# A change to a kernel

A Trainium2 kernel in raw Bass. Each change is traced through the code before it is run; then its result is given, and at the end why.

## The inputs

From the reference program:

~~~python
kernel_name = 'mk_perceiver_d1_seqx_r4_c18f9a'
~~~

The reference program's inputs, by name, type and shape:

~~~text
x: float32 [32, 64, 256]
ctx_1024: float32 [32, 1601, 256]
L0_xattn_W_Q: float32 [256, 256]
L0_xattn_b_Q: float32 [256]
L0_xattn_W_K: float32 [256, 256]
L0_xattn_b_K: float32 [256]
L0_xattn_W_V: float32 [256, 256]
L0_xattn_b_V: float32 [256]
L0_xattn_W_O: float32 [256, 256]
L0_xattn_b_O: float32 [256]
L0_attn_Win: float32 [256, 1024]
L0_attn_bin: float32 [1024]
L0_attn_Wx: float32 [512, 48]
L0_attn_bx: float32 [48]
L0_attn_Wdt: float32 [16, 512]
L0_attn_bdt: float32 [512]
L0_attn_A_log: float32 [512, 16]
L0_attn_Dp: float32 [512]
L0_attn_Wout: float32 [512, 256]
L0_attn_bout: float32 [256]
L0_ffn_router_w: float32 [8, 256]
L0_ffn_router_b: float32 [8]
L0_ffn_w1: float32 [8, 1024, 256]
L0_ffn_b1: float32 [8, 1024]
L0_ffn_w2: float32 [8, 256, 1024]
L0_ffn_b2: float32 [8, 256]
~~~

## The kernel

This version passes the check below. Parts that the changes do not touch are left out, as marked.

~~~python
import concourse.bass as bass
from concourse import mybir
from contextlib import ExitStack
F32 = mybir.dt.float32
F32R = mybir.dt.float32r
ACT = mybir.ActivationFunctionType
ALU = mybir.AluOpType
AX = mybir.AxisListType.X
P = 128
BATCH, LATENTS, DIM = 32, 64, 256
KEYS = 1601
TOK = BATCH * LATENTS
TT = TOK // P
KD = DIM // P
HEADS, HD = 16, 16
HPM = P // HD
GROUPS, HPG = HEADS // 4, 4
SIDE = HPG * HD
# ... lines 19 to 27 left out
BANK = 512
# ... lines 29 to 33 left out
TILES = [(s, min(P, KEYS - s)) for s in range(0, KEYS, P)]
CHUNK_TILES = [[0, 1, 2], [3, 4, 5], [6, 7, 8], [9, 10, 11, 12]]
CHUNKS = [(tiles[0] * P, min(KEYS, (tiles[-1] + 1) * P) - tiles[0] * P) for tiles in CHUNK_TILES]
LONGEST = 450
NT = len(TILES)
KEYS_EVEN = KEYS + KEYS % 2
VW = HD + 1
# ... lines 41 to 50 left out
def normalize_and_transpose(nc, tag, x_tok, xn, xn_T, ident, sp_start=None, pool_start=None,
                            pe_before=nothing, act_before=nothing, dve_before=nothing, pe_after=nothing,
                            by_steps=False):
    with ExitStack() as ctx:
# ... lines 55 to 99 left out
        def _(pe):
# ... lines 101 to 110 left out
            def after(g):
# ... lines 112 to 114 left out
            for g in range(LN_GROUPS + 1):
# ... lines 116 to 119 left out
                if g > 1:
                    after(g - 2)
            after(LN_GROUPS - 1)
# ... lines 123 to 156 left out
            pool.wait_ge(filled, 1)
            nc.gpsimd.affine_select(out=s.ident[:, :], in_=s.ident[:, :], compare_op=ALU.not_equal, fill=1.0,
                                    base=0, pattern=[[-1, P]], channel_multiplier=1).then_inc(filled, 1)
def project_queries(nc, d, s, xn_T):
    with ExitStack() as ctx:
        wq = ctx.enter_context(nc.sbuf_tensor("wq", [P, KD, DIM], F32))
        wk = ctx.enter_context(nc.sbuf_tensor("wk", [P, KD, DIM], F32))
        wv = ctx.enter_context(nc.sbuf_tensor("wv", [P, KD, DIM], F32))
        bq = ctx.enter_context(nc.sbuf_tensor("bq", [P, KD], F32))
        tile_mask = ctx.enter_context(nc.sbuf_tensor("tile_mask", [P, HPM], F32))
        banks = [ctx.enter_context(nc.psum_tensor(f"q_bank{i}", [P, BANK], F32)) for i in range(4)]
        loaded = ctx.enter_context(nc.semaphore("q_loaded"))
        mask_made = ctx.enter_context(nc.semaphore("mask_made"))
        hi_made = ctx.enter_context(nc.semaphore("weights_hi_made"))
        projected = ctx.enter_context(nc.semaphore("q_projected"))
        copied = ctx.enter_context(nc.semaphore("q_copied"))
        block = ctx.enter_context(nc.Block())
        @block.sync
        def _(sp):
            for dst, src in ((wq, d.W_Q), (wk, d.W_K), (wv, d.W_V)):
                sp.dma_start(dst[:, :, :], src.rearrange("(k p) n -> p k n", p=P)).then_inc(loaded, 16)
            sp.dma_start(bq[:, :], column_tiles(d.b_Q), allow_slow_non_contiguous=True).then_inc(loaded, 16)
            sp.dma_start(s.bk[:, :], column_tiles(d.b_K), allow_slow_non_contiguous=True).then_inc(loaded, 16)
        @block.gpsimd
        def _(pool):
            nc.gpsimd.memset(s.one[:, :], 1.0)
            nc.gpsimd.memset(s.ctx_whole[(len(CHUNKS) - 1) % 2][:, :, CHUNKS[-1][1]:LONGEST], 0.0)
            nc.gpsimd.memset(tile_mask[:, :], 1.0).then_inc(mask_made, 1)
            pool.wait_ge(mask_made, 1)
            nc.gpsimd.affine_select(out=tile_mask[:, :], in_=tile_mask[:, :], compare_op=ALU.is_ge,
                                    fill=0.0, base=0, pattern=[[-HD, HPM]], channel_multiplier=1) \
                .then_inc(mask_made, 1)
            pool.wait_ge(mask_made, 2)
            nc.gpsimd.affine_select(out=tile_mask[:, :], in_=tile_mask[:, :], compare_op=ALU.is_ge,
                                    fill=0.0, base=HD - 1, pattern=[[HD, HPM]], channel_multiplier=-1) \
                .then_inc(mask_made, 1)
            pool.wait_ge(mask_made, 3)
            nc.gpsimd.tensor_tensor(s.head_mask[:, :], tile_mask[:, 0:HPG], tile_mask[:, HPG:HPM], ALU.add) \
                .then_inc(mask_made, 1)
        @block.vector
        def _(dve):
            dve.wait_ge(loaded, 80)
            nc.vector.tensor_copy(s.wk_hi[:, :, :], wk[:, :, :]).then_inc(hi_made, 1)
            nc.vector.tensor_copy(s.wv_hi[:, :, :], wv[:, :, :]).then_inc(hi_made, 1)
            dve.wait_ge(hi_made, 2)
            for lo, whole, hi in ((s.wk_lo, wk, s.wk_hi), (s.wv_lo, wv, s.wv_hi)):
                nc.vector.tensor_tensor(lo[:, :, :], whole[:, :, :], hi[:, :, :].bitcast(F32), ALU.subtract) \
                    .then_inc(hi_made, 1)
            for v in s.values:
                nc.vector.memset(v[:, :, :, HD:VW], 1.0)
        @block.tensor
        def _(pe):
            pe.wait_ge(loaded, 80)
            n = 0
            for m in range(KD):
                for c in range(TOK // BANK):
                    if n >= 4:
                        pe.wait_ge(copied, n - 3)
                    for k in range(KD):
                        last = nc.tensor.matmul(banks[n % 4][:, :], wq[:, k, m * P:(m + 1) * P],
                                                xn_T[:, k, c * BANK:(c + 1) * BANK],
                                                start=(k == 0), stop=(k == KD - 1))
                    last.then_inc(projected, 1)
                    n += 1
        @block.scalar
        def _(act):
            n = 0
            for m in range(KD):
                for c in range(TOK // BANK):
                    act.wait_ge(projected, n + 1)
                    nc.scalar.activation(s.queries[:, m, c * BANK:(c + 1) * BANK], banks[n % 4][:, :],
                                         ACT.Identity, bias=bq[:, m:m + 1]).then_inc(copied, 1)
                    n += 1
PAIRS = [0, 2, 1, 3, 4, 6, 5, 7]
def keys_unit(m, c):
    return [("k", m, c)]
def values_unit(*tiles):
# ... lines 234 to 265 stand in the diff
                     or (UNITS[u][0] == "k" and UNITS[u][2] == c)) for c in range(len(CHUNKS))]
COPIED_KINDS = ("v",)
CREDIT = 2
STORE_CREDIT = 16
def attention(nc, d, s, batches=BATCH):
    with ExitStack() as ctx:
        def sb(name, shape, dt=F32):
            return ctx.enter_context(nc.sbuf_tensor(name, shape, dt))
        def sem(name):
            return ctx.enter_context(nc.semaphore(name))
        ctx_hi = [sb(f"ctx_hi{c}", [P, KD, even(size)], F32R) for c, (_, size) in enumerate(CHUNKS)]
        ctx_lo = [sb(f"ctx_lo{c}", [P, KD, even(size)], F32R) for c, (_, size) in enumerate(CHUNKS)]
        keys_lo = [sb(f"keys_lo{i}", [P, KD, KEYS_EVEN], F32R) for i in range(2)]
        keys_hi = [sb(f"keys_hi{i}", [P, KD, KEYS_EVEN], F32R) for i in range(2)]
        q_part = sb("q_part", [P, KD, LATENTS])
        q_part_hi = sb("q_part_hi", [P, KD, LATENTS], F32R)
        q_part_lo = sb("q_part_lo", [P, KD, LATENTS], F32R)
        q_lo = [sb(f"q_lo{i}", [P, KD, GCOLS], F32R) for i in range(2)]
        q_hi = [sb(f"q_hi{i}", [P, KD, GCOLS], F32R) for i in range(2)]
        max_part = [sb(f"max_part{i}", [P, HEADS // 2, len(CHUNKS)]) for i in range(2)]
        neg_max = sb("neg_max", [P, P])
        own_pair = sb("own_pair", [P, 4])
        shifts = sb("shifts", [P, BANK], F32R)
        ones = sb("ones_row", [P, P], F32R)
        probs = [sb(f"probs{i}", [P, HEADS * LATENTS]) for i in range(2)]
        mixed = [sb(f"mixed{i}", [P, 4 * LATENTS]) for i in range(2)]
        work = [ctx.enter_context(nc.psum_tensor(f"work{i}", [P, BANK], F32)) for i in range(WORK_BANKS)]
        scores = [ctx.enter_context(nc.psum_tensor(f"scores{i}", [P, KD * BANK], F32)) for i in range(2)]
        acc = ctx.enter_context(nc.psum_tensor("acc", [P, BANK], F32))
        ctx_loaded = [sem(f"ctx_loaded{i}") for i in range(2)]
        hi_split = sem("hi_split")
        lo_split = sem("lo_split")
        unit_done = sem("unit_done")
        unit_evacuated = sem("unit_evacuated")
        unit_copied = sem("unit_copied")
        keys_hi_made = sem("keys_hi_made")
        maxima_done = sem("maxima_done")
        q_parted = sem("q_parted")
        q_masked = sem("q_masked")
        scores_ready = sem("scores_ready")
        shift_made = sem("shift_made")
        exp_done = sem("exp_done")
        probs_used = sem("probs_used")
        acc_copied = sem("acc_copied")
        mixed_stored = [sem(f"mixed_stored{i}") for i in range(2)]
        block = ctx.enter_context(nc.Block())
        NC = len(CHUNKS)
        def wait_evacuated(engine, b, u):
            copied = UNITS[u][0] in COPIED_KINDS
            of_engine = [i for i in range(NU) if (UNITS[i][0] in COPIED_KINDS) == copied]
            engine.wait_ge(unit_copied if copied else unit_evacuated, b * len(of_engine) + of_engine.index(u) + 1)
        @block.sync
        def _(sp):
            def load(b):
                for c, (start, size) in enumerate(CHUNKS):
                    g = b * NC + c
                    if not isinstance(b, int) or g >= 2:
                        sp.wait_ge(lo_split, g - 1)
                    sp.dma_start(s.ctx_whole[c % 2][:, :, 0:size],
                                 d.ctx_T[bass.ds(b, 1), :, start:start + size]
                                 .rearrange("a (k p) s -> p (a k) s", p=P)).then_inc(ctx_loaded[c % 2], 16)
            for b in range(batches):
                load(b)
        @block.gpsimd
        def _(pool):
            def mask_queries(b, par, tokens):
                if not isinstance(b, int) or b >= 1:
                    pool.wait_ge(probs_used, (b - 1) * NT + CREDIT)
                    pool.wait_ge(q_masked, b * 2)
                one = s.one[:, :].rearrange("p (a b) -> p a b", a=1).to_broadcast([P, KD, LATENTS])
                nc.gpsimd.tensor_tensor(q_part[:, :, :], tokens, one, ALU.mult)
                nc.gpsimd.tensor_tensor(q_part_hi[:, :, :], tokens, one, ALU.mult).then_inc(q_parted, 1)
                pool.wait_ge(q_parted, b * 2 + 1)
                nc.gpsimd.tensor_tensor(q_part_lo[:, :, :], q_part[:, :, :], q_part_hi[:, :, :].bitcast(F32), ALU.subtract) \
                    .then_inc(q_parted, 1)
                pool.wait_ge(q_parted, b * 2 + 2)
                shape = [P, KD, HPG, LATENTS]
                for part, masked in ((q_part_hi, q_hi), (q_part_lo, q_lo)):
# ... lines 344 to 359 left out
            for c in range(NC):
                split(0, c)
            prepare(0, 0)
            for b in range(1, batches):
                prepare(b, b % 2, more=b + 1 < batches)
        @block.vector
        def _(dve):
            def split(b, c):
                n = even(CHUNKS[c][1])
                dve.wait_ge(ctx_loaded[c % 2], (b * (NC // 2) + c // 2 + 1) * 16)
                if not isinstance(b, int) or b >= 1:
                    dve.wait_ge(unit_done, (b - 1) * NU + LAST_OF_CHUNK[c] + 1)
                nc.vector.tensor_copy(ctx_hi[c][:, :, 0:n], s.ctx_whole[c % 2][:, :, 0:n]) \
                    .then_inc(hi_split, 1)
            def unit(b, par, u):
                bank = work[u % WORK_BANKS]
                if UNITS[u][0] == "k":
                    dve.wait_ge(keys_hi_made, b * len(K_UNITS) + K_UNITS.index(u) + 1)
                else:
                    dve.wait_ge(unit_done, b * NU + u + 1)
                if UNITS[u][0] == "k":
                    _, m, c = UNITS[u]
                    start, n = CHUNKS[c][0], even(CHUNKS[c][1])
                    nc.vector.scalar_tensor_tensor(keys_lo[par][:, m, start:start + n], bank[:, 0:n], s.bk[:, m:m + 1],
                                                   keys_hi[par][:, m, start:start + n].bitcast(F32),
                                                   ALU.add, ALU.subtract).then_inc(unit_evacuated, 1)
                elif UNITS[u][0] == "max":
                    _, pair, c = UNITS[u]
                    nc.vector.reduce_max(max_part[par][:, place(pair), c:c + 1], bank[:, 0:CHUNKS[c][1]], AX) \
                        .then_inc(unit_evacuated, 1)
                    if u == LAST_MAX:
                        wait_evacuated(dve, b, u)
                        nc.vector.tensor_reduce(
                            neg_max[:, :].rearrange("p (h x) -> p h x", h=2)[:, :, 0:4],
                            max_part[par][:, :, :].rearrange("p (h x) c -> p h x c", h=2), AX, ALU.max, negate=True) \
                            .then_inc(maxima_done, 1)
                else:
                    shape = [P, 4, P]
                    nc.vector.tensor_tensor(
                        shifts[:, :].rearrange("p (x q) -> p x q", x=4),
                        bank[:, 0:P].rearrange("p (a q) -> p a q", a=1).to_broadcast(shape),
                        own_pair[:, :].rearrange("p (x a) -> p x a", a=1).to_broadcast(shape), ALU.mult) \
                        .then_inc(unit_evacuated, 1)
            def prepare(b, par, more=True):
                for u in range(NU):
                    if UNITS[u][0] not in COPIED_KINDS:
                        unit(b, par, u)
                    if more and u in LAST_OF_CHUNK:
                        split(b + 1, LAST_OF_CHUNK.index(u))
            nc.vector.memset(acc[:, :], 0.0)
            nc.vector.memset(neg_max[:, :], 0.0)
            nc.vector.tensor_tensor(own_pair[:, :], s.ident[:, 0:4], s.ident[:, SIDE:SIDE + 4], ALU.add)
            nc.vector.tensor_copy(ones[:, :], s.one[:, 0:1].to_broadcast([P, P])).then_inc(shift_made, 1)
            dve.wait_ge(shift_made, 1)
            for c in range(NC):
                split(0, c)
            prepare(0, 0)
            for b in range(1, batches):
                prepare(b, b % 2, more=b + 1 < batches)
        @block.scalar
        def _(act):
            def unit(b, par, u):
                bank = work[u % WORK_BANKS]
                if UNITS[u][0] == "k":
                    _, m, c = UNITS[u]
                    start, n = CHUNKS[c][0], even(CHUNKS[c][1])
                    act.wait_ge(unit_done, b * NU + u + 1)
                    nc.scalar.activation(keys_hi[par][:, m, start:start + n], bank[:, 0:n],
                                         ACT.Identity, bias=s.bk[:, m:m + 1]).then_inc(keys_hi_made, 1)
                elif UNITS[u][0] == "v":
                    tiles = UNITS[u][1]
                    bank_tiles = bank[:, 0:len(tiles) * DIM].rearrange("p (t h e) -> p t h e", t=len(tiles), h=HEADS)
                    rows = min(TILES[t][1] for t in tiles)
                    act.wait_ge(unit_done, b * NU + u + 1)
                    if rows < P:
                        nc.scalar.copy(s.values[par][:, tiles[0], :, 0:HD], bank_tiles[:, 0, :, :])
                        tiles, bank_tiles = tiles[1:], bank_tiles[:, 1:]
# ... lines 437 to 452 stand in the diff
                nc.scalar.copy(mixed[par][:, :], acc[:, par * DIM:(par + 1) * DIM]).then_inc(acc_copied, 1)
                act.wait_ge(acc_copied, b + 1 + CREDIT)
                act.dma_start(d.mixed[bass.ds(b, 1), :, :].rearrange("a p n -> p a n"),
                              mixed[par][:, :].rearrange("p (a n) -> p a n", a=1)).then_inc(mixed_stored[par], 16)
            act.sem_inc(exp_done, CREDIT)
            act.sem_inc(acc_copied, CREDIT)
            for par in range(2):
                act.sem_inc(mixed_stored[par], STORE_CREDIT)
            for u in range(NU):
                unit(0, 0, u)
            for b in range(batches):
                attend(b, b % 2, b + 1 < batches)
            for par in range(2):
                act.wait_ge(mixed_stored[par], 16 * (batches // 2) + STORE_CREDIT)
        @block.tensor
        def _(pe):
            def unit(b, par, u):
                if UNITS[u] is None:
                    return
                kind = UNITS[u][0]
                bank = work[u % WORK_BANKS]
                if not isinstance(b, int) or b * NU + u - WORK_BANKS >= 0:
# ... lines 475 to 481 stand in the diff
                    if m == 0:
                        pe.wait_ge(lo_split, b * NC + c + 1)
                    cols = slice(m * P, (m + 1) * P)
                    parts = [(w, x, k) for w, x in ((s.wk_hi, ctx_hi), (s.wk_hi, ctx_lo), (s.wk_lo, ctx_hi))
                             for k in range(KD)]
                    for i, (w, x, k) in enumerate(parts):
                        last = nc.tensor.matmul(bank[:, 0:n], w[:, k, cols], x[c][:, k, 0:n],
                                                start=(i == 0), stop=(i == len(parts) - 1))
                elif kind == "v":
                    c = CHUNK_OF[UNITS[u][1][0]]
                    for i, t in enumerate(UNITS[u][1]):
                        start, rows = TILES[t]
                        at = start - CHUNKS[c][0]
                        parts = [(x, w, k) for k in range(KD)
                                 for x, w in ((ctx_hi, s.wv_hi), (ctx_hi, s.wv_lo), (ctx_lo, s.wv_hi))]
                        for n, (x, w, k) in enumerate(parts):
                            last = nc.tensor.matmul(bank[0:rows, i * DIM:(i + 1) * DIM],
                                                    x[c][:, k, at:at + rows], w[:, k, :],
                                                    start=(n == 0), stop=(n == len(parts) - 1))
                elif kind == "max":
                    _, pair, c = UNITS[u]
                    start, size = CHUNKS[c]
                    g, at = pair // 2, (pair % 2) * P
                    if pair == PAIRS[0]:
                        pe.wait_ge(q_masked, b * 2 + 2)
                        wait_evacuated(pe, b, UNITS.index(("k", KD - 1, c)))
                    last = nc.tensor.matmul(bank[:, 0:even(size)], q_hi[par][side(g), g // 2, at:at + P],
                                            keys_hi[par][side(g), g // 2, start:start + even(size)],
                                            start=True, stop=True)
                else:
                    pe.wait_ge(maxima_done, b + 1)
                    last = nc.tensor.matmul(bank[:, 0:P], neg_max[:, :], s.ident[:, :], start=True, stop=True)
                last.then_inc(unit_done, 1)
            def score(b, par, t):
                start, rows = TILES[t]
                bank = scores[(par * NT + t) % 2]
                pe.wait_ge(exp_done, b * NT + t + 1)
                if t == 0:
                    wait_evacuated(pe, b, K_UNITS[-1])
                parts = ((keys_hi, q_hi), (keys_lo, q_hi), (keys_hi, q_lo))
                for m in range(KD):
                    for n, (k, q) in enumerate(parts):
                        for g in (2 * m, 2 * m + 1):
                            at = column(g * HPG)
                            last = nc.tensor.matmul(bank[0:rows, at:at + GCOLS], k[par][side(g), m, start:start + rows],
                                                    q[par][side(g), m, :], start=(m == 0 and n == 0), stop=False,
                                                    skip_group_check=True)
                if t == 0:
                    wait_evacuated(pe, b, ROW)
                for h in range(2):
                    last = nc.tensor.matmul(bank[0:rows, h * BANK:(h + 1) * BANK], ones[side(h), 0:rows],
                                            shifts[side(h), :], start=False, stop=True, skip_group_check=True)
                last.then_inc(scores_ready, 1)
            def mix(b, par, t):
                rows = TILES[t][1]
                pe.wait_ge(exp_done, b * NT + t + 1 + CREDIT)
                if t == 0:
                    pe.wait_ge(acc_copied, b + 1)
                    wait_evacuated(pe, b, max(u for u in range(NU) if UNITS[u][0] == "v"))
                p = probs[(par * NT + t) % 2]
                for g in range(GROUPS):
                    for j in range(4):
                        h = 4 * g + j
                        last = nc.tensor.matmul(
                            acc[32 * j:32 * j + VW, par * DIM + g * LATENTS:par * DIM + (g + 1) * LATENTS],
                            s.values[par][0:rows, t, h, :], p[0:rows, column(h):column(h) + LATENTS],
# ... lines 548 to 569 stand in the diff
    def sb(name, shape, dt=F32):
        return ctx.enter_context(nc.sbuf_tensor(name, shape, dt))
    s = Names()
    s.queries, s.head_mask, s.bk = sb("queries", [P, KD, TOK]), sb("head_mask", [P, HPG]), sb("bk", [P, KD])
    s.one = sb("one", [P, 1])
    s.wk_hi, s.wk_lo = sb("wk_hi", [P, KD, DIM], F32R), sb("wk_lo", [P, KD, DIM], F32R)
    s.wv_hi, s.wv_lo = sb("wv_hi", [P, KD, DIM], F32R), sb("wv_lo", [P, KD, DIM], F32R)
    s.ctx_whole = [sb(f"ctx_whole{i}", [P, KD, LONGEST]) for i in range(2)]
    s.values = [sb(f"values{i}", [P, NT, HEADS, VW]) for i in range(2)]
    return s
def attention_output(nc, d, s, xn, xn_T):
    with ExitStack() as ctx:
        def sb(name, shape, dt=F32):
            return ctx.enter_context(nc.sbuf_tensor(name, shape, dt))
        def sem(name):
            return ctx.enter_context(nc.semaphore(name))
        G = HEADS // 4
        SPREAD_RING, OUTS_RING = 2, 3
        PAIR = P // LATENTS
        CB = BANK // LATENTS
        CT = BANK // P
        mixed = sb("mixed_b", [P, BATCH, G, LATENTS])
        mixed_T = sb("mixed_T", [P, G, TOK])
        row_of = sb("row_of", [P, P, 32])
        inverse = sb("inverse", [P, G * LATENTS])
        wo = sb("wo", [P, G, DIM])
        bv = sb("bv", [P, G])
        bo = sb("bo", [P, DIM])
        spread = [ctx.enter_context(nc.psum_tensor(f"o_spread{i}", [P, PAIR, G * LATENTS], F32)) for i in range(SPREAD_RING)]
        outs = [ctx.enter_context(nc.psum_tensor(f"o_outs{i}", [P, BANK], F32)) for i in range(OUTS_RING)]
        loaded, cleared, sums_loaded = sem("o_loaded"), sem("o_cleared"), sem("o_sums_loaded")
        mixed_loaded = [sem(f"mixed_loaded{c}") for c in range(TOK // BANK)]
        row_of_made = sem("row_of_made")
        inverted, spread_done, divided, biased = (
            sem("o_inverted"), sem("o_spread_done"), sem("o_divided"), sem("o_biased"))
        projected, added, bias_added = sem("o_projected"), sem("o_added"), sem("o_bias_added")
        NCH = TOK // BANK
        def sp_start(sp):
            sp.dma_start(inverse[:, :], d.mixed.rearrange("b (j i) n -> b j i n", i=32)[:, :, HD, :]
                         .rearrange("b j n -> (b j) n")).then_inc(sums_loaded, 16)
            for c in range(NCH):
                batches = slice(c * CB, (c + 1) * CB)
                sp.dma_start(mixed[:, batches, :, :].rearrange("p b g l -> p b (g l)"),
                             d.mixed.rearrange("b p n -> p b n")[:, batches, :]).then_inc(mixed_loaded[c], 16)
            load_ssm_weights(sp, d, s)
        def add_values_bias(act, c):
            act.wait_ge(divided, CT * (c + 1))
            for g in range(G):
                part = mixed_T[:, g, c * BANK:(c + 1) * BANK]
                nc.scalar.activation(part, part, ACT.Identity, bias=bv[:, g:g + 1]).then_inc(biased, 1)
        def act_start(act):
            act.dma_start(bo[:, :], d.b_O.rearrange("(a n) -> a n", a=1).to_broadcast([P, DIM])).then_inc(loaded, 16)
            act.wait_ge(cleared, 2)
            for j in range(4):
                rows = slice(32 * j, 32 * j + HD)
                act.dma_start(wo[rows, :, :], d.W_O.rearrange("(g c e) n -> c e g n", c=4, e=HD)[j]) \
                    .then_inc(loaded, 16)
                act.dma_start(bv[rows, :], d.b_V.rearrange("(g c e) -> c e g", c=4, e=HD)[j],
                              allow_slow_non_contiguous=True).then_inc(loaded, 16)
            act.wait_ge(loaded, 16 * 9)
            add_values_bias(act, 0)
        def act_before(act, c):
            if c == 0:
                act_start(act)
            if c + 1 < NCH:
                add_values_bias(act, c + 1)
        def pool_start(pool):
            clear_ssm_weights(nc, pool, s)
            nc.gpsimd.memset(wo[:, :, :], 0.0).then_inc(cleared, 1)
            nc.gpsimd.memset(bv[:, :], 0.0).then_inc(cleared, 1)
            nc.gpsimd.memset(row_of[:, :, :], 0.0).then_inc(row_of_made, 1)
            pool.wait_ge(row_of_made, 1)
            nc.gpsimd.affine_select(out=row_of[:, :, :], in_=row_of[:, :, :], compare_op=ALU.not_equal, fill=1.0,
                                    base=0, pattern=[[-1, P], [0, 32]], channel_multiplier=1) \
                .then_inc(row_of_made, 1)
            pool.wait_ge(loaded, 16 * 9)
            nc.gpsimd.tensor_tensor(s.x_tok[:, :, :], s.x_tok[:, :, :],
                                    bo[:, :].rearrange("p (a n) -> p a n", a=1).to_broadcast([P, TT, DIM]), ALU.add) \
# ... lines 648 to 731 left out
def ssm_projections(nc, d, s, xn_T):
    with ExitStack() as ctx:
# ... lines 734 to 737 left out
        BANKS, RING, ZRING = 8, 6, 4
# ... lines 739 to 775 left out
        def _(pe):
            def bank(n):
                former = n - BANKS
                if former >= Z:
                    pe.wait_ge(z_done, former - Z + 1)
                elif former >= XT:
                    pe.wait_ge(dtx_done, former - XT + 1)
                elif former >= DT:
                    pe.wait_ge(dt_raw, former - DT + 1)
                elif former >= XP:
                    pe.wait_ge(xp_done, former - XP + 1)
                elif former >= 0:
                    pe.wait_ge(xs_done, former + 1)
# ... lines 789 to 819 left out
        def _(act):
# ... lines 821 to 826 left out
            for c in range(NCH):
# ... lines 828 to 831 left out
                for i in (1, 2):
                    rows = slice(32 * i, 32 * (i + 1))
                    last = nc.scalar.activation(
                        xp[rows, :].rearrange("p (b t) -> p t b", b=BATCH)[:, c * steps:(c + 1) * steps, :],
                        out[rows, :].rearrange("p (t b) -> p t b", b=BATCH), ACT.Identity, bias=s.bx[rows, 0:1])
# ... lines 837 to 841 left out
            for n in range(TT):
# ... lines 843 to 846 left out
                nc.scalar.activation(e, e, ACT.Exp).then_inc(dt_exp, 1)
# ... lines 848 to 891 left out
TILE_STEPS = P // BATCH
NQ = P // BATCH
NG = STATE // NQ
def ssm_scan(nc, d, s):
    with ExitStack() as ctx:
# ... lines 897 to 927 left out
        def _(sp):
# ... lines 929 to 937 left out
            for t in range(STEPS):
                rows = slice(BATCH * (t % TILE_STEPS), BATCH * (t % TILE_STEPS + 1))
                if t >= REP:
                    sp.wait_ge(arg_done, 2 * (t - REP) + 2)
                for q in range(NQ):
                    sp.dma_start(delta_rep[t % REP][BATCH * q:BATCH * (q + 1), :], s.delta[rows, t // TILE_STEPS, :]) \
                        .then_inc(delta_loaded[t % REP], 16)
                if t == TILE_STEPS:
# ... lines 946 to 948 left out
                    sp.dma_start(d.rows[0:TOK, :].rearrange("(t p) n -> p t n", p=P), s.x_tok[:, :, :]) \
                        .then_inc(x_stored, 16)
                if t == 4 * TILE_STEPS:
                    sp.wait_ge(x_stored, 16)
                    for i in range(TILE_STEPS):
                        sp.dma_start(s.x_tok[BATCH * i:BATCH * (i + 1), :, :],
                                     d.rows[0:TOK, :].rearrange("(b t i) n -> i b t n", b=BATCH, i=TILE_STEPS)[i]) \
# ... lines 956 to 981 left out
        def _(act):
            act.wait_ge(a_turned, NG)
            for g in range(NG):
                nc.scalar.activation(a_rep[:, g, :], da[g // 2][:, g % 2, :], ACT.Exp).then_inc(a_made, 1)
# ... lines 986 to 991 left out
            for t in range(STEPS):
                for i in range(2):
# ... lines 994 to 996 left out
                    nc.scalar.activation(da[i][:, :, :], arg[i], ACT.Exp, scale=-1.0).then_inc(da_done, 1)
# ... lines 998 to 1002 left out
        def _(dve):
# ... lines 1004 to 1024 left out
            for t in range(STEPS):
                before, after = h[(t + 1) % 2], h[t % 2]
                for i in range(2):
# ... lines 1028 to 1030 left out
                    nc.vector.tensor_tensor(kept[i][:, :, :], da[i][:, :, :], before[:, 2 * i:2 * i + 2, :], ALU.mult) \
# ... lines 1032 to 1035 left out
                for g in range(NG):
                    dve.wait_ge(kept_done, 2 * t + g // 2 + 1)
                    nc.vector.scalar_tensor_tensor(after[:, g, :], dtx_rep[:, :], b_of[:, g, t:t + 1],
# ... lines 1039 to 1043 left out
        def _(pe):
# ... lines 1045 to 1051 left out
            def spread_dtx(t):
                rows = slice(BATCH * (t % TILE_STEPS), BATCH * (t % TILE_STEPS + 1))
                pe.wait_ge(h_done, NG * t)
                nc.tensor.matmul(dtx_rep[:, :], spread[rows, :, :].rearrange("p q b -> p (q b)"),
                                 s.dtx[rows, t // TILE_STEPS, :], start=True, stop=True).then_inc(dtx_spread, 1)
# ... lines 1057 to 1133 left out
ST = SLOTS // P
# ... lines 1135 to 1137 left out
def route(nc, d, s, xn, logits_bank):
    with ExitStack() as ctx:
# ... lines 1140 to 1143 left out
        E = EXPERTS
        zeros = sb("zeros", [P, DIM])
        rb = sb("rb", [P, E])
        earlier = sb("earlier", [P, P])
# ... lines 1148 to 1154 left out
        before = sb("before", [P, TT, E, E])
# ... lines 1156 to 1169 left out
        slot = sb("slot", [P, TT, 2])
# ... lines 1171 to 1197 left out
        def _(sp):
            sp.dma_start(rb[:, :], d.router_b.rearrange("(a e) -> a e", a=1).to_broadcast([P, E])).then_inc(loaded, 16)
            for i in range(2):
                sp.dma_start(d.rows[0:2 * TOK, :].rearrange("(t i p) n -> p t i n", p=P, i=2)[:, :, i, :], xn[:, :, :]) \
                    .then_inc(rows_stored, 16)
            sp.wait_ge(zeros_made, 1)
            sp.dma_start(d.rows[2 * TOK:2 * TOK + P, :], zeros[:, :]).then_inc(rows_stored, 16)
# ... lines 1205 to 1250 left out
        def _(act):
            act.wait_ge(shifted, 1)
            nc.scalar.activation(coef[:, :, :], coef[:, :, :], ACT.Exp).then_inc(exped, 1)
        @block.vector
        def _(dve):
# ... lines 1256 to 1275 left out
            nc.vector.tensor_tensor(before[:, :, :, :], across(L, tee), over(L, tee), ALU.is_gt)
# ... lines 1277 to 1279 left out
            then(nc.vector.tensor_tensor(before[:, :, :, :], before[:, :, :, :], same[:, :, :, :], ALU.add))
            then(nc.vector.tensor_reduce(place[:, :, :], before[:, :, :, :], AX, ALU.add))
# ... lines 1282 to 1309 left out
            for i, (away, pick) in enumerate(((FAR, ALU.min), (-FAR, ALU.max))):
                then(nc.vector.tensor_scalar(masked[:, :, :], chosen[:, :, :], -away, away, ALU.mult, ALU.add))
                then(nc.vector.tensor_tensor(masked[:, :, :], masked[:, :, :], place[:, :, :], ALU.add))
                slot_i = slot[:, :, i]
# ... lines 1314 to 1318 left out
            slots = slot[:, :, :].rearrange("p t i -> p (t i)")
# ... lines 1320 to 1348 left out
def experts(nc, d, s):
    with ExitStack() as ctx:
# ... lines 1351 to 1362 left out
        rows = [sb(f"rows{i}", [P, ST, DIM]) for i in range(2)]
# ... lines 1364 to 1399 left out
        def _(pool):
            def gather(j, par):
                for t in range(ST):
                    nc.gpsimd.indirect_dma_start(rows[par][:, t, :], None, d.rows,
# ... lines 1404 to 1501 left out
        def _(pe):
            def turn(j, par):
                pe.wait_ge(rows_loaded[par], (j - par) * (8 * ST) + 16 * ST)
                at_least(pe, x_split, j)
                for k in range(KD):
                    for t in range(ST):
                        last = nc.tensor.transpose(turned[:, (k * ST + t) * P:(k * ST + t + 1) * P],
                                                   rows[par][:, t, k * P:(k + 1) * P], s.ident[:, :])
# ... lines 1510 to 1640 left out
def build(nc, shapes):
    def array(name):
        return nc.dram_tensor(f"in_{name}", shapes[name], F32, kind="ExternalInput").ap()
# ... lines 1644 to 1655 left out
    d.rows = nc.dram_tensor("scratch_rows", (2 * TOK + P, DIM), F32).ap()
# ... lines 1657 to 1667 left out
~~~

## The check

Each version is built for the chip and then run in the instruction-level simulator with its race detector on. The run must end, and the outputs must be finite and agree with the reference within bounds. A version can fail by a data race, a semaphore race, a deadlock, NaN or inf, wrong values, a read of memory that it has not written, or a refusal by the build. The simulator fills memory that was never written with NaN and refuses most reads of bytes that still belong to an earlier tile. The race detector takes semaphore waits and drains, with what follows from them, as order. Queue order serves between TensorE's matmuls and transposes, except in the row-tile case below; on another engine it does not order a compute instruction's write after an earlier compute instruction's read, whatever the distance. It also counts as data races, when nothing orders them, two engines on one PSUM bank and 32-partition quadrant, reads included; two matmuls from different row tiles of one tiling mode into one bank and quadrant; and two Pool instructions in which different Q7 cores both read or both write the same 16 partitions, the cores being counted from each operand's start partition. A wait on an engine's compute instruction covers its earlier compute instructions. Most reads of SBUF or PSUM bytes last written under another tensor's name are refused, padding included.

## Change 1, to the kernel above

~~~diff
--- before.py
+++ after.py
@@ -234,32 +234,36 @@
     return [("v", tiles)]
 def maxima(c, first, last):
     return [("max", pair, c) for pair in PAIRS[first:last]]
-BESIDE_TILES = [
-    ([], []),
-    ([], keys_unit(0, 0) + keys_unit(1, 0) + values_unit(2)),
-    (maxima(0, 0, 2), maxima(0, 2, 4)),
-    ([], keys_unit(0, 1) + keys_unit(1, 1) + values_unit(5)),
-    (maxima(0, 4, 6), maxima(0, 6, 8)),
-    (maxima(1, 0, 2), keys_unit(0, 2) + keys_unit(1, 2) + values_unit(8)),
-    (maxima(1, 2, 4), maxima(1, 4, 6)),
-    (maxima(1, 6, 8), keys_unit(0, 3) + keys_unit(1, 3) + values_unit(0, 1)),
-    (maxima(2, 0, 2), maxima(2, 2, 4)),
-    (maxima(2, 4, 6), maxima(2, 6, 8) + values_unit(3, 4) + values_unit(6, 7)),
-    (maxima(3, 0, 2), maxima(3, 2, 4)),
-    (maxima(3, 4, 6), maxima(3, 6, 8) + values_unit(9, 10)),
-    ([], [("row",)] + values_unit(11, 12)),
+PAIRS_OF_TILES = [
+    ([0, 1], [[], []],
+     keys_unit(0, 0) + keys_unit(1, 0) + values_unit(0, 1)),
+    ([2, 3], [maxima(0, 0, 2), maxima(0, 2, 4)],
+     maxima(0, 4, 6) + keys_unit(0, 1) + keys_unit(1, 1) + values_unit(2)),
+    ([4, 5], [maxima(0, 6, 8), maxima(1, 0, 2)],
+     maxima(1, 2, 4) + keys_unit(0, 2) + keys_unit(1, 2) + values_unit(3, 4)),
+    ([6, 7], [maxima(1, 4, 6), maxima(1, 6, 8)],
+     maxima(2, 0, 2) + keys_unit(0, 3) + keys_unit(1, 3) + values_unit(5)),
+    ([8, 9], [maxima(2, 2, 4), maxima(2, 4, 6)],
+     maxima(2, 6, 8) + values_unit(6, 7) + values_unit(8)),
+    ([10, 11], [maxima(3, 0, 2), maxima(3, 2, 4)],
+     maxima(3, 4, 6) + values_unit(9, 10)),
+    ([12], [maxima(3, 6, 8)],
+     values_unit(11, 12) + [("row",)]),
 ]
-UNITS = [unit for before, after in BESIDE_TILES for unit in before + after]
+UNITS = [unit for tiles, before, after in PAIRS_OF_TILES for unit in sum(before, []) + after]
 NU = len(UNITS)
 ROW = UNITS.index(("row",))
 LAST_MAX = max(u for u in range(NU) if UNITS[u][0] == "max")
 WORK_BANKS = 3
 UNITS += [None] * (-NU % WORK_BANKS)
 BESIDE = []
-for before, after in BESIDE_TILES:
-    start = sum(len(units) for places in BESIDE for units in places)
-    BESIDE.append([list(range(start, start + len(before))),
-                   list(range(start + len(before), start + len(before) + len(after)))])
+upto = 0
+for tiles, before, after in PAIRS_OF_TILES:
+    places = []
+    for units in before + [after]:
+        places.append(list(range(upto, upto + len(units))))
+        upto += len(units)
+    BESIDE.append((tiles, places[:-1], places[-1]))
 K_UNITS = [u for u in range(NU) if UNITS[u][0] == "k"]
 CHUNK_OF = {t: c for c, tiles in enumerate(CHUNK_TILES) for t in tiles}
 LAST_OF_CHUNK = [max(u for u in range(NU) if (UNITS[u][0] == "v" and CHUNK_OF[UNITS[u][1][0]] == c)
@@ -437,16 +441,17 @@
                     nc.scalar.copy(s.values[par][0:rows, tiles[0]:tiles[0] + len(tiles), :, 0:HD], bank_tiles[0:rows]) \
                         .then_inc(unit_copied, 1)
             def attend(b, par, ahead):
-                for t in range(NT):
-                    n = b * NT + t
-                    slot = (par * NT + t) % 2
-                    rows = TILES[t][1]
-                    act.wait_ge(scores_ready, n + 1)
-                    act.wait_ge(probs_used, n + 1)
-                    nc.scalar.activation(probs[slot][0:rows, :], scores[slot][0:rows, :], ACT.Exp,
-                                         scale=1.0 / HD ** 0.5).then_inc(exp_done, 1)
+                for tiles, before, after in BESIDE:
+                    for t in tiles:
+                        n = b * NT + t
+                        slot = (par * NT + t) % 2
+                        rows = TILES[t][1]
+                        act.wait_ge(scores_ready, n + 1)
+                        act.wait_ge(probs_used, n + 1)
+                        nc.scalar.activation(probs[slot][0:rows, :], scores[slot][0:rows, :], ACT.Exp,
+                                             scale=1.0 / HD ** 0.5).then_inc(exp_done, 1)
                     if ahead:
-                        for u in BESIDE[t][0] + BESIDE[t][1]:
+                        for u in after:
                             unit(b + 1, 1 - par, u)
                 act.wait_ge(probs_used, b * NT + NT + CREDIT)
                 act.wait_ge(mixed_stored[par], (b - par) * 8 + STORE_CREDIT)
@@ -475,7 +480,8 @@
                     if u >= WORK_BANKS:
                         wait_evacuated(pe, b, u - WORK_BANKS)
                     else:
-                        wait_evacuated(pe, b - 1, min(u + len(UNITS) - WORK_BANKS, NU - 1))
+                        former = u + len(UNITS) - WORK_BANKS
+                        wait_evacuated(pe, b - 1, former if former < NU else former - WORK_BANKS)
                 if kind == "k":
                     _, m, c = UNITS[u]
                     n = even(CHUNKS[c][1])
@@ -548,22 +554,20 @@
                             start=(t == 0 and g == 0), stop=(t == NT - 1), skip_group_check=True)
                 last.then_inc(probs_used, 1)
             def attend(b, par, ahead):
-                for t in range(NT):
+                for tiles, before, after in BESIDE:
+                    for t, units in zip(tiles, before):
+                        if ahead:
+                            for u in units:
+                                unit(b + 1, 1 - par, u)
+                        score(b, par, t)
                     if ahead:
-                        for u in BESIDE[t][0]:
+                        for u in after:
                             unit(b + 1, 1 - par, u)
-                    if t + 1 < NT:
-                        score(b, par, t + 1)
-                    if ahead:
-                        for u in BESIDE[t][1]:
-                            unit(b + 1, 1 - par, u)
-                    mix(b, par, t)
-                if ahead:
-                    score(b + 1, 1 - par, 0)
+                    for t in tiles:
+                        mix(b, par, t)
             pe.sem_inc(probs_used, CREDIT)
             for u in range(NU):
                 unit(0, 0, u)
-            score(0, 0, 0)
             for b in range(batches):
                 attend(b, b % 2, b + 1 < batches)
 def attention_memory(nc, ctx):
~~~

### Trace

1. The diff, in order.
 - The tile table becomes `PAIRS_OF_TILES`. It gives a new order of `UNITS`, which moves `ROW`, `LAST_MAX`, `K_UNITS`, `LAST_OF_CHUNK` and the `work` bank of some units.
 - `BESIDE` becomes triples (tiles, unit lists before, units after).
 - ACT `attend` runs the exps of a pair and then only the `after` units.
 - PE `unit` changes the former unit waited on at the batch wrap.
 - PE `attend` runs the scores of a pair, the `after` units, then the mixes. The score carried ahead, including `score(0, 0, 0)`, is gone.

2. The unit list by index.
 - 0 k00, 1 k10, 2 v(0,1)
 - 3-8 max c0, 9 k01, 10 k11, 11 v(2)
 - 12-13 max c0, 14-17 max c1, 18 k02, 19 k12, 20 v(3,4)
 - 21-24 max c1, 25-26 max c2, 27 k03, 28 k13, 29 v(5)
 - 30-35 max c2, 36 v(6,7), 37 v(8)
 - 38-43 max c3, 44 v(9,10), 45-46 max c3, 47 v(11,12), 48 row

 That is 8 k, 8 v, 32 max and 1 row, so NU = 49 as before, and two `None` pad to 51. Every tile 0..12 has a v unit. ROW = 48, LAST_MAX = 46, K_UNITS[-1] = 28. `zip(tiles, before)` has 2 and 2 entries for the six pairs and 1 and 1 for tile 12, so no unit is dropped. ACT handles only k and v, and every `before` list holds only max, so ACT skips nothing it owes.

3. Does the wrap wait name the right bank? `former = u + len(UNITS) - WORK_BANKS` is u + 48. For u=0 it is 48 (bank 0, row, DVE). For u=1 it is 49, not below NU, so 46 (bank 1, max, DVE). For u=2 it is 50, so 47 (bank 2, v, ACT). Each is the last user of the bank, and `wait_evacuated` selects the semaphore by kind. For 47 the target is (b-1)*8+8 on `unit_copied`; for 48 it is (b-1)*41+41 on `unit_evacuated`. Both counters rise in unit order on one engine. The bank is safe.

4. Are the operands of each unit ready in the new order? A k unit with m=0 waits `lo_split`. The v units of a chunk all come after its k(0,c): 2 and 11 after 0, 20 and 29 after 9, 36 and 37 after 18, 44 and 47 after 27. The first max of each chunk is `PAIRS[0]` at 3, 14, 25 and 38, after k(1,c) at 1, 10, 19 and 28, and it waits on that unit's evacuation. DVE's keys_lo write comes after `keys_hi_made`, so keys_hi is covered. The row unit waits `maxima_done`, made after unit 46 on DVE.

5. Can score, exp and mix lock? With CREDIT = 2, score n waits `exp_done` >= n+1, which is exp n-2. Exp n waits score n and `probs_used` >= n+1, which is mix n-2. Mix n waits exp n.
 - First pair: score 0, score 1, units 0-2, mix 0, mix 1. Exps 0 and 1 run on credit.
 - Middle: score 2 needs exp 0, score 3 needs exp 1, exp 2 needs mix 0, exp 3 needs mix 1, the exps issued earlier on ACT and the mixes issued earlier on PE.
 - Last: score 12 needs exp 10, exp 12 needs mix 10. Then n=13 of batch 1 needs exp 11 and mix 11.

 The slot is (par*13+t)%2, so tile 13 takes slot 1 after tile 12 in slot 0. The chain holds.

6. Can a unit wait on PE block an exp that ACT must finish first? ACT does the `after` units after the exps of the pair, whose scores PE has already issued. Inside [2,3]: unit 5 waits on 2, copied after exps 0 and 1; unit 9 waits on 6 (DVE); unit 11 waits on 8. Unit 12 then waits on k01 at 9, whose keys_hi ACT makes after exps 2 and 3, both scored earlier. Late: unit 39 waits on v 36, 40 on v 37, 47 on v 44, each in a completed earlier `after` group on ACT. No cycle there.

7. Row now follows v(11,12). `LAST_OF_CHUNK` is [11, 29, 37, 47], ascending, so DVE splits chunks 0, 1, 2, 3 in that order. At u=47 DVE does `split(b + 1, 3)` before evacuating row 48. Does that close a cycle with `score` at t=0, which waits on ROW? The split needs unit 47, which PE issues before that score and which waits only on 44. It also needs the chunk 3 load, whose `sp.wait_ge(lo_split, g - 1)` asks for the Pool's chunk 1 split. The Pool's `split` and `prepare` bodies are left out. The printed `mask_queries(b, ...)` waits on `(b - 1) * NT + CREDIT`, mixes two batches back, already issued on PE. No printed line makes that split depend on the score waiting for ROW, so no cycle is shown.

8. Do shared buffers get overwritten too early?
 - `shifts` is one buffer. DVE rewrites it after `unit_done` of row, which PE issues after score 12 of the current batch. The Trainium skill's tensor engine page says matmuls start and complete in program order, and the wait on row covers earlier PE work. Batch b's shifts are no longer being read.
 - `neg_max` is rewritten after unit 46; its reader, the previous row, was evacuated long before.
 - `keys_hi[1-par]` and `values[1-par]` are written by ACT after `unit_done` of a unit behind all scores and mixes of batch b-1.
 - `q_hi` and `q_lo` are rewritten once the mixes two batches back are done, and the corresponding scores precede those mixes on PE.
 - `ctx_hi[c]` is rewritten after the last unit of chunk c; the list in step 7 is its maximum over both k and v.

9. PSUM. The skill's PSUM page makes two engines on one bank and quadrant an error. `scores0` and `scores1` are separate tensors, and score n waits for exp n-2, so exp of one slot runs beside writes to the other. For `acc`, PE's mix 0 of batch b+1 waits `acc_copied` >= b+2, which with credit 2 is the copy of batch b; ACT's copy waits on all 13 mixes of b. Scores 0 and 1 of the next batch may run ahead of that copy, but in other banks. Adjacent mixes t and t+1 now both write `acc`; they start at row 0 with 128 rows, so they share a row tile. Successive max units on different `side` rows fall in different work banks, and reuse three units later sits behind an evacuation.

10. The prologue: PE and ACT both run all 49 units for batch 0, DVE `prepare(0, 0)` does likewise, and the first score is now inside `attend(0)`, waiting on K_UNITS[-1], ROW and the exp credit. On the final batch `ahead` is false and no units run beside the scores, exps and mixes; no increment is left waited for. Module names `before` and `after` are shadowed by locals in the printed functions, and `place` is distinct from `places`. No tensor grows and no arithmetic changes.

11. The riskiest new order is DVE's `split(b + 1, 3)` ahead of row's evacuation, closed by unit 47 preceding row on PE and the printed Pool wait reaching only older mixes. The riskiest access is the bank reuse at the wrap, closed by `former if former < NU else former - WORK_BANKS`. No fault was found; the residual doubt is the left-out Pool body. The forecast is a pass.

Verdict before the run: it passes the check (chance of passing: 89 in 100).

### Result

The version passed the check. It also gave the right result on a Trainium2 chip.

## Why change 1 passed

A near version failed with a data race:

~~~text
PsumBankConflict: PSUM bank conflict (core 0): PE WRITE(work2) and the earlier Activation READ(work2) both use PSUM bank 2, partitions 0-31, and nothing orders them: the earlier instruction is Activation instruction #37 and engine PE is only synchronized with Activation instructions through #35.
Prior Instruction I-4264 : ACT TensorCopy out=[dt.float32@values0_set+3264:[[3536, 65], [17, 16], [1, 16]]] in=[dt.float32@work2_set+256:[[512, 65], [1, 256]]]  update:S[unit_copied]++1
[cut]
~~~

From that version to this one:

~~~diff
--- before.py
+++ after.py
@@ -481,5 +481,6 @@
                         wait_evacuated(pe, b, u - WORK_BANKS)
                     else:
-                        wait_evacuated(pe, b - 1, min(u + len(UNITS) - WORK_BANKS, NU - 1))
+                        former = u + len(UNITS) - WORK_BANKS
+                        wait_evacuated(pe, b - 1, former if former < NU else former - WORK_BANKS)
                 if kind == "k":
                     _, m, c = UNITS[u]
~~~

The change moves `[("row",)]` behind `values_unit(11, 12)`, so v(11,12) is unit 47 in `work2` and row is unit 48 in `work0`. Unit 2 of the next batch writes `work2`. PE must therefore wait for the ACT copy of unit 47.

The near version's `min(u + len(UNITS) - WORK_BANKS, NU - 1)` gives min(50, 48) = 48. That is row, counted on DVE's `unit_evacuated`, so no wait on `unit_copied` covers the copy. Unit 2 is issued after scores 0 and 1, but before `mix`, whose wait would cover that copy. The message names this pair: PE writing `work2`, and the earlier ACT read that updates `unit_copied`. The output offset 3264 = 12*16*17 with 65 rows is tile 12.

The passing line takes 50 - 3 = 47 and waits on `unit_copied`. The rule is in the check and the PSUM skill page: two engines on one bank and quadrant need an order, reads included.

The starting kernel also had `min`. There v(11,12) was unit 48, so `min` waited on ACT. Row, in `work2`, was covered by the ROW wait in `score(b + 1, 1 - par, 0)`, issued before the following batch's units. The change moves that score to the start of its own batch, where its ROW wait still precedes the next batch's units. Among what it moves behind unit 2 is mix 0, whose wait on the last v unit came before unit 2 in the starting kernel.

The trace in hindsight. Step 3 decided it: formers 48, 46 and 47 for u = 0, 1, 2, with 47 counted on `unit_copied`; the recount agrees.

Step 9 is false in "which with credit 2 is the copy of batch b". After batch b's copy `acc_copied` is b+3, so `acc_copied >= b+2` reaches only the copy of batch b-1. What orders the copy of batch b before mix 0 of batch b+1 is the mix's wait `b * NT + t + 1 + CREDIT` on `exp_done`: that exp follows the copy and its `act.wait_ge(acc_copied, b + 1 + CREDIT)` on ACT.

Step 7 rested partly on the left-out Pool bodies. The result settles its deadlock doubt for this build and run.

To carry over. When units that rotate over PSUM banks are reordered, recompute for each wrap index which unit last used that bank and which engine's semaphore counts its evacuation. Also list the waits of any instruction, here mix 0 among them, that the reorder moves behind the reuse.
